# A change to a kernel

A Trainium2 kernel in raw Bass. Each change is traced through the code before it is run; then its result is given, and at the end why.

## The inputs

The reference program's inputs, by name, type and shape:

~~~text
x: float32 [8, 128, 512]
itok_B_3_7: int32 [8]
itok_Bx16_0_63: int32 [8, 16]
itok_B_207_1644: int32 [8]
L0_cond_A: float32 [8, 512, 16]
L0_cond_B: float32 [8, 16, 512]
L0_attn_weight_qkv: float32 [6144, 512]
L0_attn_weight_proj: float32 [512, 4096]
L0_cond2_Wq: float32 [4096, 512]
L0_cond2_Wk: float32 [1024, 512]
L0_cond2_Wv: float32 [1024, 512]
L0_cond2_Wo: float32 [512, 4096]
L0_cond2_q_norm_w: float32 [128]
L0_cond2_k_norm_w: float32 [128]
L0_cond2_k_cache: float32 [64, 32, 8, 128]
L0_cond2_v_cache: float32 [64, 32, 8, 128]
L0_ffn_W_base: float32 [512, 512]
L0_ffn_b_base: float32 [512]
L0_ffn_W_gate: float32 [8, 512]
L0_ffn_A: float32 [8, 16, 512]
L0_ffn_B: float32 [8, 512, 16]
~~~

## The kernel

This version passes the check below. Parts that the changes do not touch are left out, as marked.

~~~python
from contextlib import ExitStack
import numpy as np
import concourse.bass as bass
from concourse import mybir
F32 = mybir.dt.float32
F32R = mybir.dt.float32r
BF16 = mybir.dt.bfloat16
I32 = mybir.dt.int32
U32 = mybir.dt.uint32
ALU = mybir.AluOpType
ACT = mybir.ActivationFunctionType
AX = mybir.AxisListType
P = 128
N = 8
HID = 512
NC_ = HID // P
R = 16
G = 8
HG = 4
NH = G * HG
PAGE = 32
CACHED = 512
KC = CACHED // P
KEYS = CACHED + P
E = 8
SCALE = float(1.0 / np.sqrt(128.0))
EPS_RMS = 1e-6
NEG = -3.0e38
MASKED = -1.0e30
QW = HG * P
PW = QW + 2 * P
TILES_W = 10
def inverse_frequencies():
    return (np.float32(1.0) / np.power(np.float32(10000.0), np.arange(0, P, 2, dtype=np.float32) / np.float32(P))
            ).astype(np.float32)
def block_program(nc, x, ids_adapter, table_pages, cache_len, lora_a, lora_b, w_qkv, w_proj, wq, wk, wv, wo,
                  q_norm, k_norm, k_cache, v_cache, w_base, b_base, w_gate, ex_a, ex_b, out):
    KB = 1024
    base0 = (nc.sbuf_base + 63) // 64 * 64
    ctx = ExitStack()
    with ctx:
        def at(name, shape, dt, kb):
            return nc.alloc_sbuf_tensor_at(name, shape, dt, offset=base0 + int(kb * KB))
        def sem(name):
            return ctx.enter_context(nc.semaphore(name))
# ... lines 46 to 88 left out
        rope_b = at("rope_b", [P, HG + 1, P], F32, 120.5)
        kT_hi = at("kT_hi", [P, 2, KEYS], F32R, 123)
        kT_lo = at("kT_lo", [P, 2, KEYS], F32R, 128)
        wa_hi = at("wa_hi", [P, 2, NC_, PW], F32R, 136)
        wa_lo = at("wa_lo", [P, 2, NC_, PW], F32R, 160)
        wtile = at("wtile", [P, 2, HID], F32, 184)
        kraw = at("kraw", [P, 2, KC, P], F32, 188)
        vraw = at("vraw", [P, 2, KC, P], F32, 192)
        tab = at("tab", [P, 2, 4, P], F32, 196)
        mask = at("mask", [P, 2, KEYS], BF16, 200)
        v_hi = at("v_hi", [P, KC + 1, P], F32R, 202.5)
        v_lo = at("v_lo", [P, KC + 1, P], F32R, 133)
        wbraw = at("wbraw", [P, NC_, HID], F32, 136)
        earaw = at("earaw", [P, HID], F32, 144)
        gateraw = at("gateraw", [E, HID], F32, 146)
        ebraw = at("ebraw", [P, E, NC_, R], F32, 148)
        wbT = at("wbT", [P, NC_, HID], F32, 150)
        gaT = at("gaT", [P, NC_, P + E], F32, 158)
        ebT = at("ebT", [P, HID], F32, 161)
        yT = at("yT", [P, 2, NC_, P], F32, 163)
        hw = at("hw", [P, 2, E, R], F32, 167)
        hwT = at("hwT", [P, 2, P], F32, 168)
# ... lines 111 to 117 left out
        before = at("before", [P, E, E], F32, 182)
        ident = at("ident", [P, P], F32, 205)
        zl = at("zl", [P, N, R], F32, 205.5)
        SM = 206.0
# ... lines 122 to 127 left out
        ss = at("ss", [P, 2, HG + 1], F32, SM + 0.1875)
        ms = at("ms", [P, 2, HG + 1], F32, SM + 0.25)
        rs = at("rs", [P, 2, HG + 1], F32, SM + 0.3125)
# ... lines 131 to 134 left out
        halfs = at("halfs", [P, HG + 1], F32, SM + 0.5)
# ... lines 136 to 138 left out
        kvown = at("kvown", [P, 2, P], F32, SM + 0.8125)
# ... lines 140 to 142 left out
        ps_a = ctx.enter_context(nc.psum_tensor("ps_a", [P, 2 * HID], F32))
        ps_b = ctx.enter_context(nc.psum_tensor("ps_b", [P, 2 * HID], F32))
        ps_t = [ctx.enter_context(nc.psum_tensor(f"ps_t{i}", [P, HID], F32)) for i in range(2)]
        ps_q = ctx.enter_context(nc.psum_tensor("ps_q", [P, HID], F32))
        ps_o = ctx.enter_context(nc.psum_tensor("ps_o", [P, HID], F32))
        ps_s = [ps_a, ps_b]
        x2_d = nc.dram_tensor("x2_scratch", [N, P, HID], F32, kind="Internal").ap()
        tab_d = nc.dram_tensor("tab_scratch", [N, P, 4 * P], F32, kind="Internal").ap()
        mask_d = nc.dram_tensor("mask_scratch", [N, P, CACHED], BF16, kind="Internal").ap()
# ... lines 152 to 212 left out
        e_done = sem("e_done")
        r_done = sem("r_done")
        p_dve = sem("p_dve")
        p_act = sem("p_act")
        aq_full = sem("aq_full")
        akv_full = sem("akv_full")
        sq_done = sem("sq_done")
        st_pool = sem("st_pool")
        st_done = sem("st_done")
        ro_ab = sem("ro_ab")
        rq_done = sem("rq_done")
        kv_copied = sem("kv_copied")
        sqq_done = sem("sqq_done")
        smx0 = sem("smx0")
        rk_ab = sem("rk_ab")
        rk_done = sem("rk_done")
        vs_hi = sem("vs_hi")
        vs_lo = sem("vs_lo")
        vc_hi = sem("vc_hi")
# ... lines 232 to 258 left out
        W_FIRST = {0: 0, 1: 1, 2: 3, 3: 4, 4: 6, 5: 7, 6: 9}
        W_COUNT = {0: 1, 1: 2, 2: 1, 3: 2, 4: 1, 5: 2, 6: 1, 7: 0}
        PRO = TILES_W + 3
        def groups_of(n, last):
            w = [] if last else [f"W{W_FIRST[n] + i}" for i in range(W_COUNT[n])] if W_COUNT[n] else []
            nxt = not (last and n == N - 1)
            return w + ["K"] * nxt + ["D0", "D1", "D2"] + ["q"] * nxt + ["D3"] + ["k"] * nxt + ["DS"]
        PER_G = sum(len(groups_of(n, False)) for n in range(N))
        assert PER_G % 2 == 0
        def t_index(n, name, last):
            i = sum(len(groups_of(m, last)) for m in range(n)) + groups_of(n, last).index(name)
            return i, (PRO + i) % 2
        LATE_DMAS = 3 + E + 1
        TB_ALL = 32
        TB_ANGLES = 16
        PAIRS = [(s, tp) for s in range(N) for tp in range(s // 2 + 1)]
        def w_dst(wa, wo_t, wpar, t):
            one = bass.ds(wpar, 1)
            if t < 6:
                return wa[:, one, :, t * P:(t + 1) * P].rearrange("p a c m -> p (a c) m")
            return wo_t[:, one, :, (t - 6) * P:(t - 5) * P].rearrange("p a h m -> p (a h) m")
        def hi_lo_target(name, g, kpar1, lo):
            if name == "K":
                return (kT_hi, kT_lo)[lo][:, kpar1, 0:CACHED], HID
# ... lines 283 to 293 left out
        def wait_alone(eng, s, value):
            eng.wait_ge(s, value)
            eng.sem_inc(waits_alone, 1)
        block = ctx.enter_context(nc.Block())
        @block.sync
        def _(sp):
# ... lines 300 to 317 left out
            def load_weights(g, par):
                sp.dma_start(wraw[:, par, :, :],
                             w_qkv[bass.ds(g * 6 * P, 6 * P), :].rearrange("(t p) o -> p t o", p=P)
                             ).then_inc(wq_in[par], 16)
                sp.dma_start(wpraw[:, par, :, :],
                             w_proj[:, bass.ds(g * QW, QW)].rearrange("(t p) e -> p t e", p=P)
                             ).then_inc(wp_in[par], 16)
# ... lines 325 to 332 left out
            def load_tables(n, par):
                sp.dma_start(tab[:, par, :, :].rearrange("p a d -> p (a d)"), tab_d[n]).then_inc(tab_in[par], 16)
                sp.dma_start(mask[:, par, 0:CACHED], mask_d[n]).then_inc(tab_in[par], 16)
            def load_wtile(g, t, slot):
                if t < HG:
                    src = wq[bass.ds(g * QW + t * P, P), :]
                elif t == HG:
                    src = wk[bass.ds(g * P, P), :]
                elif t == HG + 1:
                    src = wv[bass.ds(g * P, P), :]
                else:
                    src = wo[(t - 6) * P:(t - 5) * P, bass.ds(g * QW, QW)]
                sp.dma_start(wtile[:, slot, :], src).then_inc(wt_in[slot], 16)
# ... lines 346 to 364 left out
            def step(g, n, last):
                J = g * N + n
# ... lines 367 to 404 left out
        def _(pool):
# ... lines 406 to 419 left out
            pool.affine_select(out=blockmask[:], in_=blockmask[:], compare_op=ALU.is_ge, fill=0.0, base=R - 1,
                               pattern=[[R, N]], channel_multiplier=-1).then_inc(bmask_ok, 1)
            pool.memset(halfs[:], -0.5).then_inc(iota_ok, 1)
            pool.memset(mask[:, :, CACHED:KEYS], 0.0).then_inc(iota_ok, 1)
            pool.wait_ge(pages_in, 16)
            pool.wait_ge(iota_ok, 5)
            for q in range(4):
                rows = slice(PAGE * q, PAGE * q + PAGE)
                pool.tensor_scalar(idx_a[rows, :], pages[rows, :].rearrange("p (m q) -> p m q", q=4)[:, :, q],
                                   float(PAGE * G), float(-PAGE * G * q), ALU.mult, ALU.add).then_inc(idx_ok, 1)
            pool.wait_ge(idx_ok, 4)
            pool.tensor_tensor(idx_a[:], idx_a[:], slot8[:].broadcast_to([P, N * KC]), ALU.add).then_inc(idx_ok, 1)
            pool.wait_ge(idx_ok, 5)
            def gather(rows_d, raw, arrived, idx, n, par):
                for c in range(KC):
                    k = n * KC + c
                    pool.indirect_dma_start(raw[:, par, c, :], None, rows_d,
                                            bass.IndirectOffsetOnAxis(idx[:, k:k + 1].bitcast(U32), 0)
                                            ).then_inc(arrived[par], 16)
            pool.wait_ge(tab_out, 32 * N)
            for n in range(2):
                gather(k_rows, kraw, kg_in, idx_a, n, n)
                gather(v_rows, vraw, vg_in, idx_a, n, n)
            def stats(J, par):
                wait_alone(pool, sq_done, J + 1)
                pool.tensor_scalar(ms[:, par, :], ss[:, par, :], 1.0 / P, EPS_RMS, ALU.mult, ALU.add
                                   ).then_inc(st_pool, 1)
                wait_alone(pool, st_pool, J * 2 + 1)
                pool.tensor_tensor(rs[:, par, :], ms[:, par, :], halfs[:], ALU.pow).then_inc(st_pool, 1)
                wait_alone(pool, st_pool, J * 2 + 2)
                pool.tensor_scalar(qs[:, par, :], rs[:, par, 0:HG], -SCALE, None, ALU.mult).then_inc(st_done, 1)
            stats(0, 0)
            for i in range(2):
                pool.wait_ge(x2_out[i], 16 * (N // 2))
            def step(g, n, last):
                J = g * N + n
                par = n % 2
                more = not (last and n >= N - 2)
                if n == 0 and not last:
                    pool.tensor_scalar(idx_b[:], idx_a[:], 1.0, None, ALU.add).then_inc(ix_ok, 1)
                    wait_alone(pool, ix_ok, g * 2 + 1)
                idx = idx_a if n < N - 2 else idx_b
# ... lines 462 to 496 left out
            for n in range(N):
                pool.wait_ge(x2r_in[n % 2], 16 * (n // 2 + 1))
                pool.tensor_tensor(x2r[:, n % 2, :], x2r[:, n % 2, :], bias_b[:], ALU.add).then_inc(x2b, 1)
        def mm3(pe, o, l_hi, l_lo, r_hi, r_lo, start, stop):
            pe.matmul(o, l_hi, r_lo, start=start, stop=False)
            pe.matmul(o, l_lo, r_hi, start=False, stop=False)
            return pe.matmul(o, l_hi, r_hi, start=False, stop=stop)
        @block.tensor
        def _(pe):
            pe.wait_ge(ident_ok, 2)
            for n in range(N):
                pe.wait_ge(x_in[n // 4], 16)
                if n >= 2:
                    pe.wait_ge(xt_act if n % 2 == 0 else xt_dve, n // 2)
                for c in range(NC_):
                    mm = pe.transpose(ps_t[n % 2][:, c * P:(c + 1) * P], xin[:, n, c * P:(c + 1) * P], ident[:])
# ... lines 513 to 535 left out
                def transposed(i, srcs):
                    pe.wait_ge(t2_done, t0 + i + 1)
                    for c, src in enumerate(srcs):
                        mm = pe.transpose(ps_t[i % 2][:, c * P:(c + 1) * P], src, ident[:])
                    return mm.then_inc(t2_full, 1)
                def w_group(t):
                    return transposed(t, [wraw[:, par, t, :].rearrange("p (o j) -> p o j", j=NC_)[:, :, j]
                                          for j in range(NC_)])
                def p_group(h):
                    return transposed(6 + h, [wpraw[:, par, ot, h * P:(h + 1) * P] for ot in range(NC_)])
                def fold(t):
                    pe.wait_ge(t2_done, t0 + t + 1 + 2)
                    for j in range(NC_):
                        mm = pe.matmul(ps_a[:, t * P:(t + 1) * P], wT[:, t, j, :], aall[:, :, j, :],
                                       start=(j == 0), stop=(j == NC_ - 1))
                    return mm
                def scores_s(s):
                    if s == 0:
                        pe.wait_ge(mix_done, g + 1)
                    pe.wait_ge(y_done, g * 8 + s + 1)
                    o = (ps_o if s % 2 == 0 else ps_q)[:, 0:HG * R * (s + 1)]
                    pe.matmul(o.rearrange("p (h m) -> p h m", h=HG), zlT[:, s, :], mix[:, :, 0:R * (s + 1)],
                              start=True, stop=True).then_inc(y_full, 1)
                def fold_out(h):
                    pe.wait_ge(t2_done, t0 + 6 + h + 1 + 2)
                    done = fv_act if h % 2 == 0 else fv_dve
                    pe.wait_ge(done, g * 2 + h // 2 + 1)
                    pe.matmul(ps_b[:, (h % 2) * HID:(h % 2 + 1) * HID], folded[:, 5, :], wpT[:, h, :],
                              start=True, stop=True).then_inc(fv_full, 1)
# ... lines 565 to 600 left out
            def z_transposes(k):
                pe.wait_ge(z_done, k + 1)
                for half in range(2):
                    if k >= 1:
                        pe.wait_ge(zt_done, 2 * (k - 1) + half + 1)
                    for i in range(4):
                        g = 4 * half + i
                        mm = pe.transpose(ps_t[half][:, i * P:(i + 1) * P],
                                          z_ring[:, k % 2, g * HG:(g + 1) * HG, :].rearrange("p h m -> p (h m)"),
                                          ident[:])
                    mm.then_inc(zt_full, 1)
            def z_products(k):
                s, tp = PAIRS[k]
                o = ps_o if s % 2 == 0 else ps_q
                if tp == 0 and s >= 2:
                    pe.wait_ge(out2_done, s - 1)
                for g in range(G):
                    if g % 4 == 0:
                        pe.wait_ge(zt_done, 2 * k + g // 4 + 1)
                    mm = pe.matmul(o[:, :], zT_ring[:, k % 2, g, :], fold_v[:, tp, g, :],
                                   start=(tp == 0 and g == 0), stop=(tp == s // 2 and g == G - 1))
                if tp == s // 2:
                    mm.then_inc(out2_full, 1)
            def x2_transposes(s):
                pe.wait_ge(out2_done, s + 1)
                if s >= 2:
                    pe.wait_ge(x2t_lo, s - 1)
                for c in range(NC_):
                    mm = pe.transpose(ps_b[:, (s % 2) * HID + c * P:(s % 2) * HID + (c + 1) * P],
                                      x2sb[:, s % 2, c * P:(c + 1) * P], ident[:])
                mm.then_inc(x2t_full, 1)
# ... lines 632 to 641 left out
            def transposed(idx, bank, outs_ins):
                pe.wait_ge(t_lo, idx + 1)
                for o, i in outs_ins:
                    mm = pe.transpose(ps_t[bank][:, o * P:(o + 1) * P], i, ident[:])
                return mm.then_inc(t_full, 1)
            def w_tile(idx, bank, t, arrivals):
                pe.wait_ge(wt_in[t % 2], arrivals)
                transposed(idx, bank, [(c, wtile[:, t % 2, c * P:(c + 1) * P]) for c in range(NC_)])
            def k_group(idx, bank, g, n):
                pe.wait_ge(kg_in[n % 2], (g * 4 + n // 2 + 1) * 64)
                transposed(idx, bank, [(c, kraw[:, n % 2, c, :]) for c in range(KC)])
            def project_q(n, wpar, cs):
                for c in cs:
                    wh, wl = (w[:, bass.ds(wpar, 1), c, 0:QW].rearrange("p a m -> p (a m)") for w in (wa_hi, wa_lo))
                    mm = mm3(pe, ps_q[:, :], x2T_hi[:, c, n, :], x2T_lo[:, c, n, :], wh, wl, c == 0, c == NC_ - 1)
                if cs[-1] == NC_ - 1:
                    mm.then_inc(aq_full, 1)
            def project_kv(n, wpar):
                for c in range(NC_):
                    wh, wl = (w[:, bass.ds(wpar, 1), c, QW:PW].rearrange("p a m -> p (a m)") for w in (wa_hi, wa_lo))
                    mm = mm3(pe, ps_o[:, 0:2 * P], x2T_hi[:, c, n, :], x2T_lo[:, c, n, :], wh, wl,
                             c == 0, c == NC_ - 1)
                mm.then_inc(akv_full, 1)
# ... lines 665 to 676 left out
            def values(cs, own_group, last_head_group):
                for c in cs:
                    if c == 0:
                        pe.wait_ge(t_lo, last_head_group + 1 + 2)
                    if c == KC:
                        pe.wait_ge(t_lo, own_group + 1 + 2)
                    mm = mm3(pe, ps_o[:, :], v_hi[:, c, :], v_lo[:, c, :], pT_hi[:, c, :], pT_lo[:, c, :],
                             c == 0, c == KC)
                if cs[-1] == KC:
                    mm.then_inc(pv_full, 1)
            def out_proj(wpar, heads):
                for h in heads:
                    wh, wl = (w[:, bass.ds(wpar, 1), h, :].rearrange("p a m -> p (a m)") for w in (wo_hi, wo_lo))
                    mm = mm3(pe, ps_o[:, :], oT_hi[:, h, :], oT_lo[:, h, :], wh, wl, h == 0, h == HG - 1)
                if heads[-1] == HG - 1:
                    mm.then_inc(f_full, 1)
            def step(g, n, first, last):
                J = g * N + n
# ... lines 695 to 703 left out
                def idx(name):
                    i, bank = t_index(n, name, last)
                    return base + i, bank
                def scores(h):
                    pe.wait_ge(s_read, J * 4 + h + 1)
                    s, q = ps_s[h % 2], slice(h * P, (h + 1) * P)
                    mm3(pe, s[:, 0:CACHED], qT_hi[:, q], qT_lo[:, q], kT_hi[:, par, 0:CACHED],
                        kT_lo[:, par, 0:CACHED], True, True)
                    mm3(pe, s[:, CACHED:KEYS], qT_hi[:, q], qT_lo[:, q], kT_hi[:, par, CACHED:KEYS],
                        kT_lo[:, par, CACHED:KEYS], True, True).then_inc(s_full, 1)
                def probs_group(h):
                    pe.wait_ge(p_dve if h < 2 else p_act, J * 2 + h % 2 + 1)
                    transposed(*idx(f"D{h}"), [(c, sm[:, h, c * P:(c + 1) * P]) for c in range(KC)])
                pe.wait_ge(t_lo, start + (2 if first else 1))
                scores(0)
                scores(1)
                for name in names:
                    if name[0] == "W":
                        t = int(name[1:])
                        w_tile(*idx(name), t, (g + 1) * (16 * TILES_W // 2) + 16 * (t // 2 + 1))
                if not first:
                    pe.wait_ge(f_done, J)
                    pe.wait_ge(vc_lo, J)
                    values(range(KC + 1), start - 1, start - 3)
                if nxt:
                    k_group(*idx("K"), g + (n == N - 1), n1)
                    pe.wait_ge(rq_done, J + 1)
                    pe.wait_ge(sq_done, J + 1)
                    if n == N - 1:
                        pe.wait_ge(t_lo, base + t_index(6, "W9", last)[0] + 1 + 2)
                    project_q(n1, wpar1, [0, 1])
                probs_group(0)
                scores(2)
                if nxt:
                    project_q(n1, wpar1, [2, 3])
                probs_group(1)
                scores(3)
# ... lines 741 to 746 left out
                if not first:
                    if nxt:
                        pe.wait_ge(kv_copied, J + 2)
                    out_proj(wpar0, [0])
                if nxt:
                    pe.wait_ge(rq_done, J + 2)
                    transposed(*idx("q"), [(h, rope_a[:, h, :]) for h in range(HG)])
                if not first:
                    out_proj(wpar0, [1])
                probs_group(3)
                if not first:
                    out_proj(wpar0, [2])
                if nxt:
                    pe.wait_ge(rk_done, J + 2)
                    transposed(*idx("k"), [(0, rope_a[:, HG, :])])
                if not first:
                    out_proj(wpar0, [3])
                transposed(*idx("DS"), [(h, sm[:, h, CACHED:KEYS]) for h in range(HG)])
            for n in range(N):
                step(0, n, True, False)
            with pe.Fori(1, G - 1) as g:
# ... lines 768 to 779 left out
            def late(i, outs_ins, k=P, m=P):
                if i >= 2:
                    pe.wait_ge(lt_done, i - 1)
                for o, src in outs_ins:
                    mm = pe.transpose(ps_t[i % 2][0:m, o * P:o * P + k], src, ident[0:k, 0:k])
                mm.then_inc(lt_full, 1)
# ... lines 786 to 793 left out
            def y_transposes(n):
                if n >= 2:
                    pe.wait_ge(yt_done, n - 1)
                for c in range(NC_):
                    mm = pe.transpose(ps_t[n % 2][:, c * P:(c + 1) * P], y[:, n, c * P:(c + 1) * P], ident[:])
                mm.then_inc(yt_full, 1)
            def base_and_gate(n):
                pe.wait_ge(yt_done, n + 1)
                if n >= 2:
                    pe.wait_ge(fin_done, n - 1)
                    pe.wait_ge(hw_done, n - 1)
                for c in range(NC_):
                    pe.matmul(ps_b[:, (n % 2) * HID:(n % 2) * HID + P + E], yT[:, n % 2, c, :], gaT[:, c, :],
                              start=(c == 0), stop=(c == NC_ - 1)).then_inc(g_full, 1)
                for c in range(NC_):
                    pe.matmul(ps_a[:, (n % 2) * HID:(n % 2 + 1) * HID], yT[:, n % 2, c, :], wbT[:, c, :],
                              start=(c == 0), stop=False)
            def experts(n):
                pe.wait_ge(hw_done, n + 1)
                if n >= 1:
                    pe.wait_ge(ht_done, n)
                pe.transpose(ps_q[:, 0:P], hw[:, n % 2, :, :].rearrange("p e r -> p (e r)"), ident[:]
                             ).then_inc(ht_full, 1)
                pe.wait_ge(ht_done, n + 1)
                pe.matmul(ps_a[:, (n % 2) * HID:(n % 2 + 1) * HID], hwT[:, n % 2, :], ebT[:, :],
                          start=False, stop=True).then_inc(d_full, 1)
# ... lines 820 to 828 left out
        def _(act):
# ... lines 830 to 836 left out
            def part_a(gp, par):
                g = gp * 2 + par
                def copy_group(i):
                    act.wait_ge(t2_full, g * 10 + i + 1)
                    if i < 6:
                        dst, src = wT[:, i, :, :], ps_t[i % 2][:, :].rearrange("p (c b) -> p c b", c=NC_)
                    else:
                        dst, src = wpT[:, i - 6, :], ps_t[i % 2][:, :]
                    act.activation(dst, src, ACT.Copy).then_inc(t2_done, 1)
                def fold_v_copy(h):
                    act.wait_ge(fv_full, g * 4 + h + 1)
                    for tp in range(4):
                        ins = act.activation(
                            fold_v[2 * R * h:2 * R * h + 2 * R, tp, bass.ds(g, 1), :].rearrange("p a m -> p (a m)"),
                            ps_b[2 * R * tp:2 * R * tp + 2 * R, (h % 2) * HID:(h % 2 + 1) * HID], ACT.Copy)
                    ins.then_inc(fv_act, 1)
                for i in range(8):
                    copy_group(i)
# ... lines 855 to 868 left out
            def zt_copy(k):
                for half in range(2):
                    act.wait_ge(zt_full, 2 * k + half + 1)
                    if k >= 2 and half == 0:
                        pass
                    act.activation(zT_ring[:, k % 2, 4 * half:4 * half + 4, :].rearrange("p g m -> p (g m)"),
                                   ps_t[half][:, :], ACT.Copy).then_inc(zt_done, 1)
            def x2_hi(s):
                act.wait_ge(x2t_full, s + 1)
                act.activation(x2T_hi[:, :, s, :],
                               ps_b[:, (s % 2) * HID:(s % 2 + 1) * HID].rearrange("p (c b) -> p c b", c=NC_),
                               ACT.Copy).then_inc(x2t_hi, 1)
            for k in range(len(PAIRS)):
                zt_copy(k)
# ... lines 883 to 888 left out
                    act.activation(cos_t[:], cos_t[:], ACT.Sin).then_inc(sin_ok, 1)
            x2_hi(N - 2)
            x2_hi(N - 1)
            def copy_hi(idx, bank, dst, width=HID):
                act.wait_ge(t_full, idx + 1)
                src = ps_t[bank][:, 0:width]
                if len(dst.shape) == 3:
                    src = src.rearrange("p (c m) -> p c m", c=dst.shape[1])
                act.activation(dst, src, ACT.Copy).then_inc(t_hi, 1)
            def squares(J, heads):
                if heads[0] < HG:
                    act.wait_ge(aq_full, J + 1)
                else:
                    act.wait_ge(akv_full, J + 1)
                    act.activation(kvown[:, :, :].rearrange("p a d -> p (a d)"), ps_o[:, 0:2 * P], ACT.Copy
                                   ).then_inc(kv_copied, 1)
                    act.wait_ge(kv_copied, J + 1)
                for h in heads:
                    src = ps_q[:, h * P:(h + 1) * P] if h < HG else kvown[:, 0, :]
                    ins = act.activation(rope_b[:, h, :], src, ACT.Square, accum_out=ss_of(J)[:, h:h + 1])
                ins.then_inc(sq_done if heads[0] == HG else sqq_done, 1)
            ss_par = [0]
            def ss_of(J):
                return ss[:, ss_par[0], :]
            for t in range(TILES_W):
                copy_hi(t, t % 2, w_dst(wa_hi, wo_hi, 0, t))
            squares(0, range(HG))
            squares(0, [HG])
            copy_hi(TILES_W, TILES_W % 2, kT_hi[:, 0, 0:CACHED])
            copy_hi(TILES_W + 1, (TILES_W + 1) % 2, qT_hi[:, :])
            copy_hi(TILES_W + 2, TILES_W % 2, kT_hi[:, 0, CACHED:KEYS], P)
            def output_hi(count):
                act.wait_ge(pv_full, count + 1)
                act.activation(oT_hi[:, :, :].rearrange("p h m -> p (h m)"), ps_o[:, :], ACT.Copy).then_inc(o_hi, 1)
            def step(g, n, first, last):
                first = first and n == 0
                J = g * N + n
# ... lines 926 to 928 left out
                kpar1 = 1 - n % 2
                def group(name):
                    i, bank = t_index(n, name, last)
                    dst, width = hi_lo_target(name, g, kpar1, 0)
                    copy_hi(base + i, bank, dst, width)
                def exponentials(h):
                    act.wait_ge(s_read, J * 4 + h + 1 + 2)
                    act.activation(sm[:, h, :], sm[:, h, :], ACT.Exp, bias=mn[:, h:h + 1], scale=-1.0,
                                   accum_out=den[:, h:h + 1]).then_inc(e_done, 1)
                def own_v_hi():
                    act.wait_ge(kv_copied, J + 1)
                    act.wait_ge(pv_full, J + 1)
                    act.activation(v_hi[:, KC, :], kvown[:, 1, :], ACT.Copy).then_inc(vs_hi, 1)
                def normalise(h):
                    act.wait_ge(r_done, J * 4 + h + 1)
                    act.activation(sm[:, h, :], sm[:, h, :], ACT.Copy, scale=rd[:, h:h + 1]).then_inc(p_act, 1)
                w = [m for m in names if m[0] == "W"]
                exponentials(0)
# ... lines 947 to 949 left out
                if len(w) > 1:
                    group(w[1])
                if not first:
                    output_hi(J)
                own_v_hi()
                if nxt:
                    group("K")
                group("D0")
                exponentials(2)
                ss_par[0] = 1 - n % 2
                if nxt:
                    squares(J + 1, range(HG))
                group("D1")
                normalise(2)
                exponentials(3)
                if nxt:
                    squares(J + 1, [HG])
                group("D2")
                normalise(3)
                if nxt:
                    group("q")
                group("D3")
                if nxt:
                    group("k")
                group("DS")
            for n in range(N):
                step(0, n, True, False)
            with act.Fori(1, G - 1) as g:
                for n in range(N):
# ... lines 979 to 982 left out
            for i in range(7):
# ... lines 984 to 992 left out
                else:
                    dst = ebT[:, :].rearrange("p (o j) -> p j o", j=NC_)
                    src = b[:, :].rearrange("p (j o) -> p j o", j=NC_)
                act.activation(dst, src, ACT.Copy).then_inc(lt_done, 1)
            def y_copy(n):
                act.wait_ge(yt_full, n + 1)
                if n >= 2:
                    act.wait_ge(g_full, NC_ * (n - 1))
                    act.wait_ge(ht_full, n - 1)
                act.activation(yT[:, n % 2, :, :].rearrange("p c m -> p (c m)"), ps_t[n % 2][:, :], ACT.Copy
                               ).then_inc(yt_done, 1)
            def gate_exp(n):
                act.wait_ge(gm, n + 1)
                act.activation(routes[:, n % 2, 0, :], ps_b[:, (n % 2) * HID + P:(n % 2) * HID + P + E], ACT.Exp,
                               bias=route1[:, n % 2, 0:1], accum_out=route1[:, n % 2, 1:2]).then_inc(ge, 1)
            def hw_copy(n):
                act.wait_ge(ht_full, n + 1)
                act.activation(hwT[:, n % 2, :], ps_q[:, 0:P], ACT.Copy).then_inc(ht_done, 1)
            y_copy(0)
            for n in range(N):
# ... lines 1013 to 1019 left out
        def _(dve):
# ... lines 1021 to 1024 left out
            dve.wait_ge(bt_full, 1)
            dve.tensor_copy(bselT[:, :, :].rearrange("p c m -> p (c m)"), ps_q[:, :]).then_inc(bt_done, 1)
            dve.memset(score[:], NEG).then_inc(smx0, 1)
            dve.wait_ge(bmask_ok, 3)
# ... lines 1029 to 1042 left out
                def scores_s(s):
                    w = R * (s + 1)
                    dve.wait_ge(y_full, g * 8 + s + 1)
                    dve.wait_ge(y_red, g * 8 + s + 1)
                    src = (ps_o if s % 2 == 0 else ps_q)[:, 0:HG * w].rearrange("p (h m) -> p h m", h=HG)
                    zz = zl[:, 0:s + 1, :].rearrange("p n r -> p (n r)").unsqueeze(1).broadcast_to([P, HG, w])
                    dve.tensor_tensor(prod[:, s % 2, :, 0:w], src, zz, ALU.mult).then_inc(y_done, 1)
                def sums_s(s):
                    dve.wait_ge(y_done, g * 8 + s + 1 + 2)
                    dve.tensor_reduce(score[:, s, bass.ds(g * HG, HG), 0:s + 1],
                                      prod[:, s % 2, :, 0:R * (s + 1)].rearrange("p h (t r) -> p h t r", r=R),
                                      AX.X, ALU.add).then_inc(y_red, 1)
                def fold_v_copy(h):
                    dve.wait_ge(fv_full, g * 4 + h + 1)
                    for tp in range(4):
                        ins = dve.tensor_copy(
                            fold_v[2 * R * h:2 * R * h + 2 * R, tp, bass.ds(g, 1), :].rearrange("p a m -> p (a m)"),
                            ps_b[2 * R * tp:2 * R * tp + 2 * R, (h % 2) * HID:(h % 2 + 1) * HID])
                    ins.then_inc(fv_dve, 1)
# ... lines 1062 to 1099 left out
            def z_pair(k):
                s, tp = PAIRS[k]
                dve.wait_ge(prob, s // 4 + 1)
                if k >= 2:
                    dve.wait_ge(zt_full, 2 * (k - 1))
                pr = score[:, s, :, 2 * tp:2 * tp + 2].unsqueeze(3).broadcast_to([P, NH, 2, R])
                zz = zl[:, 2 * tp:2 * tp + 2, :].unsqueeze(1).broadcast_to([P, NH, 2, R])
                dve.tensor_tensor(z_ring[:, k % 2, :, :].rearrange("p h (t r) -> p h t r", r=R), pr, zz, ALU.mult
                                  ).then_inc(z_done, 1)
            def x2_sum(s):
                dve.wait_ge(out2_full, s + 1)
                dve.wait_ge(xres_in[s % 2], 16 * (s // 2 + 1))
                if s >= 2:
                    dve.wait_ge(x2_out[s % 2], 16 * (s // 2))
                    dve.wait_ge(x2t_full, s - 1)
                dve.tensor_tensor(x2sb[:, s % 2, :], ps_o[:, :] if s % 2 == 0 else ps_q[:, :],
                                  xres[:, s % 2, :], ALU.add).then_inc(out2_done, 1)
            def x2_low(s):
                dve.wait_ge(x2t_hi, s + 1)
                dve.tensor_tensor(x2T_lo[:, :, s, :],
                                  ps_b[:, (s % 2) * HID:(s % 2 + 1) * HID].rearrange("p (c b) -> p c b", c=NC_),
                                  x2T_hi[:, :, s, :].bitcast(F32), ALU.subtract).then_inc(x2t_lo, 1)
            def angles():
# ... lines 1123 to 1136 left out
                for dst, quarter in ((sin_t, 0.0), (cos_t, 0.25)):
# ... lines 1138 to 1144 left out
                    dve.scalar_tensor_tensor(out=turns2[:], in0=turns[:], scalar=-c1, in1=theta[:],
                                             op0=ALU.mult, op1=ALU.add).then_inc(tb, 1)
                    dve.wait_ge(tb, i + 4)
                    dve.scalar_tensor_tensor(out=dst[:], in0=turns[:], scalar=-c2, in1=turns2[:],
                                             op0=ALU.mult, op1=ALU.add).then_inc(tb, 1)
                    dve.wait_ge(tb, i + 5)
                    i += 5
                dve.tensor_scalar(cos_t[:], cos_t[:], float(np.pi / 2), None, ALU.add).then_inc(tb, 1)
                dve.wait_ge(tb, i + 1)
                for dst in (sin_t, cos_t):
                    dve.tensor_scalar(dst[:], dst[:], 3.1415925, -3.1415925, ALU.min, ALU.max).then_inc(tb, 1)
                assert i + 3 == TB_ANGLES
            def tables():
                dve.wait_ge(sin_ok, 2)
                for which, w in ((0, qn_b), (2, kn_b)):
# ... lines 1160 to 1163 left out
                    dve.scalar_tensor_tensor(out=tabs[:, :, which + 1, 0:64], in0=sin_t[:], scalar=-1.0,
                                             in1=w[:, 64:128].unsqueeze(1).broadcast_to([P, N, 64]),
                                             op0=ALU.mult, op1=ALU.mult).then_inc(tb, 1)
                    dve.tensor_tensor(tabs[:, :, which + 1, 64:128], sin_t[:],
                                      w[:, 0:64].unsqueeze(1).broadcast_to([P, N, 64]), ALU.mult).then_inc(tb, 1)
                for n in range(N):
                    dve.tensor_scalar(maskall[:, n, :], keyidx[:], len_f[:, n:n + 1], MASKED, ALU.is_ge, ALU.mult
# ... lines 1171 to 1194 left out
            dve.sem_inc(t_lo, 2)
            dve.sem_inc(s_read, 2)
            dve.sem_inc(f_done, 1)
            def copy_lo(idx, bank, hi, lo, width=HID):
                dve.wait_ge(t_hi, idx + 1)
                src = ps_t[bank][:, 0:width]
                if len(hi.shape) == 3:
                    src = src.rearrange("p (c m) -> p c m", c=hi.shape[1])
                dve.tensor_tensor(lo, src, hi.bitcast(F32), ALU.subtract).then_inc(t_lo, 1)
            def rope_q(J, par):
                q = ps_q[:, :].rearrange("p (h d) -> p h d", h=HG)
                dve.wait_ge(aq_full, J + 1)
                dve.wait_ge(tab_in[par], tab_count(J, par))
                dve.wait_ge(sqq_done, J + 1)
                ta = tab[:, par, 0, :].unsqueeze(1).broadcast_to([P, HG, P])
                dve.tensor_tensor(rope_a[:, 0:HG, :], q, ta, ALU.mult).then_inc(ro_ab, 1)
                for half in range(2):
                    a, b = 64 * half, 64 * (1 - half)
                    ins = dve.tensor_tensor(rope_b[:, 0:HG, a:a + 64], q[:, :, b:b + 64],
                                            tab[:, par, 1, a:a + 64].unsqueeze(1).broadcast_to([P, HG, 64]), ALU.mult)
                    ins.then_inc(ro_ab, 1)
                dve.wait_ge(ro_ab, (J + 1) * 3)
                dve.tensor_tensor(rope_a[:, 0:HG, :], rope_a[:, 0:HG, :], rope_b[:, 0:HG, :], ALU.add
                                  ).then_inc(rq_done, 1)
            def rope_k(J, par):
                k = kvown[:, 0, :]
                dve.wait_ge(st_done, J + 1)
                r = rs[:, par, HG:HG + 1]
                dve.scalar_tensor_tensor(out=rope_a[:, HG, :], in0=k, scalar=r, in1=tab[:, par, 2, :],
                                         op0=ALU.mult, op1=ALU.mult).then_inc(rk_ab, 1)
                for half in range(2):
                    a, b = 64 * half, 64 * (1 - half)
                    dve.scalar_tensor_tensor(out=rope_b[:, HG, a:a + 64], in0=k[:, b:b + 64], scalar=r,
                                             in1=tab[:, par, 3, a:a + 64], op0=ALU.mult, op1=ALU.mult
                                             ).then_inc(rk_ab, 1)
                dve.wait_ge(rk_ab, (J + 1) * 3)
                dve.tensor_tensor(rope_a[:, HG, :], rope_a[:, HG, :], rope_b[:, HG, :], ALU.add).then_inc(rk_done, 1)
            tab_g = [0, 0]
            def tab_count(J, par):
                g, n = tab_g
                return (g * 4 + n // 2 + 1) * 32
            for t in range(TILES_W):
                copy_lo(t, t % 2, w_dst(wa_hi, wo_hi, 0, t), w_dst(wa_lo, wo_lo, 0, t))
            rope_q(0, 0)
            rope_k(0, 0)
            copy_lo(TILES_W, TILES_W % 2, kT_hi[:, 0, 0:CACHED], kT_lo[:, 0, 0:CACHED])
            copy_lo(TILES_W + 1, (TILES_W + 1) % 2, qT_hi[:, :], qT_lo[:, :])
            copy_lo(TILES_W + 2, TILES_W % 2, kT_hi[:, 0, CACHED:KEYS], kT_lo[:, 0, CACHED:KEYS], P)
            def output_lo(count):
                dve.wait_ge(o_hi, count)
                dve.tensor_tensor(oT_lo[:, :, :].rearrange("p h m -> p (h m)"), ps_o[:, :],
                                  oT_hi[:, :, :].rearrange("p h m -> p (h m)").bitcast(F32), ALU.subtract
                                  ).then_inc(o_lo, 1)
            def add_output(count, m):
                dve.wait_ge(f_full, count)
                dve.tensor_tensor(y[:, m, :], ps_o[:, :], y[:, m, :], ALU.add).then_inc(f_done, 1)
            def step(g, n, first, last):
                J = g * N + n
# ... lines 1253 to 1256 left out
                w = [m for m in names if m[0] == "W"]
                def group(name):
                    i, bank = t_index(n, name, last)
                    hi, width = hi_lo_target(name, g, 1 - par, 0)
                    lo, _ = hi_lo_target(name, g, 1 - par, 1)
                    copy_lo(base + i, bank, hi, lo, width)
                def least(h):
                    wait_alone(dve, s_full, J * 4 + h + 1)
                    if h == 0:
                        wait_alone(dve, st_done, J + 1)
                        wait_alone(dve, tab_in[par], (g * 4 + n // 2 + 1) * 32)
                    dve.tensor_tensor_reduce(out=sm[:, h, :], in0=ps_s[h % 2][:, 0:KEYS], in1=mask[:, par, :],
                                             scale=qs[:, par, h:h + 1], scalar=3.0e38, op0=ALU.add, op1=ALU.min,
                                             accum_out=mn[:, h:h + 1]).then_inc(s_read, 1)
                def reciprocal(h):
                    dve.wait_ge(e_done, J * 4 + h + 1)
                    dve.reciprocal(rd[:, h:h + 1], den[:, h:h + 1]).then_inc(r_done, 1)
                def normalise(h):
                    reciprocal(h)
                    dve.wait_ge(r_done, J * 4 + h + 1)
                    dve.tensor_scalar(sm[:, h, :], sm[:, h, :], rd[:, h:h + 1], None, ALU.mult).then_inc(p_dve, 1)
                if not (first and n < 2):
                    add_output(J - 1, (n - 2) % N)
# ... lines 1280 to 1287 left out
                if not (first and n < 1):
                    output_lo(J)
                dve.wait_ge(vs_hi, J + 1)
                dve.tensor_tensor(v_lo[:, KC, :], kvown[:, 1, :], v_hi[:, KC, :].bitcast(F32), ALU.subtract
                                  ).then_inc(vs_lo, 1)
                if nxt:
                    group("K")
                group("D0")
                least(2)
                reciprocal(2)
                group("D1")
                least(3)
                tab_g[:] = [g + (n == N - 1), (n + 1) % N]
                if nxt:
                    rope_q(J + 1, 1 - par)
                reciprocal(3)
                group("D2")
                if nxt:
                    rope_k(J + 1, 1 - par)
                    group("q")
                group("D3")
                if nxt:
                    group("k")
                group("DS")
            for n in range(N):
                step(0, n, True, False)
            with dve.Fori(1, G - 1) as g:
                for n in range(N):
                    step(g, n, False, False)
# ... lines 1317 to 1322 left out
            RT = 11
            def route(n):
# ... lines 1325 to 1330 left out
                def after_last():
                    dve.wait_ge(rt, c[0])
                def chained(ins):
                    c[0] += 1
                    ins.then_inc(rt, 1)
                dve.wait_ge(g_full, NC_ * (n + 1))
                dve.tensor_reduce(neg_max, g_ps[:, P:P + E], AX.X, ALU.max, negate=True).then_inc(gm, 1)
# ... lines 1338 to 1364 left out
                dve.scalar_tensor_tensor(out=hw[:, i, :, :], in0=g_ps[:, 0:P].rearrange("p (e r) -> p e r", r=R),
                                         scalar=inv, in1=wgt.unsqueeze(2).broadcast_to([P, E, R]),
                                         op0=ALU.mult, op1=ALU.mult).then_inc(hw_done, 1)
            def finish(n):
                dve.wait_ge(d_full, n + 1)
                dve.wait_ge(x2b, n + 1)
                if n >= 2:
                    dve.wait_ge(fin_out[n % 2], 16 * (n // 2))
                dve.tensor_tensor(fin[:, n % 2, :], ps_a[:, (n % 2) * HID:(n % 2 + 1) * HID], x2r[:, n % 2, :],
                                  ALU.add).then_inc(fin_done, 1)
# ... lines 1375 to 1379 left out
_INS = ['x', 'itok_B_3_7', 'itok_Bx16_0_63', 'itok_B_207_1644', 'L0_cond_A', 'L0_cond_B', 'L0_attn_weight_qkv',
# ... lines 1381 to 1383 left out
_OUTS = [((8, 128, 512), 'float32')]
def kernel(**inputs):
# ... lines 1386 to 1391 left out
    for name in _INS:
        a = _np.ascontiguousarray(inputs[name])
        arrays[f"in_{name}_dram"] = a
        args.append(nc.dram_tensor(f"in_{name}_dram", a.shape, _mybir.dt.from_np(a.dtype), kind="ExternalInput").ap())
    for i, (shape, dtype) in enumerate(_OUTS):
        dt = _mybir.dt.from_np(_np.dtype(dtype))
        args.append(nc.dram_tensor(f"out_{i}_dram", shape, dt, kind="ExternalOutput").ap())
# ... lines 1399 to 1403 left out
~~~

## The check

Each version is built for the chip and then run in the instruction-level simulator with its race detector on. The run must end, and the outputs must be finite and agree with the reference within bounds. A version can fail by a data race, a semaphore race, a deadlock, NaN or inf, wrong values, a read of memory that it has not written, or a refusal by the build. The simulator fills memory that was never written with NaN and refuses most reads of bytes that still belong to an earlier tile.

## Change 1, to the kernel above

~~~diff
--- before.py
+++ after.py
@@ -98,6 +98,7 @@
         mask = at("mask", [P, 2, KEYS], BF16, 200)
         v_hi = at("v_hi", [P, KC + 1, P], F32R, 202.5)
         v_lo = at("v_lo", [P, KC + 1, P], F32R, 133)
+        squares = at("squares", [P, P], F32, 135.5)
         wbraw = at("wbraw", [P, NC_, HID], F32, 136)
         earaw = at("earaw", [P, HID], F32, 144)
         gateraw = at("gateraw", [E, HID], F32, 146)
@@ -219,6 +220,7 @@
         sq_done = sem("sq_done")
         st_pool = sem("st_pool")
         st_done = sem("st_done")
+        rms_k = sem("rms_k")
         ro_ab = sem("ro_ab")
         rq_done = sem("rq_done")
         kv_copied = sem("kv_copied")
@@ -442,11 +444,16 @@
                 gather(v_rows, vraw, vg_in, idx_a, n, n)
             def stats(J, par):
                 wait_alone(pool, sq_done, J + 1)
-                pool.tensor_scalar(ms[:, par, :], ss[:, par, :], 1.0 / P, EPS_RMS, ALU.mult, ALU.add
+                pool.tensor_scalar(ms[:, par, HG:], ss[:, par, HG:], 1.0 / P, EPS_RMS, ALU.mult, ALU.add
                                    ).then_inc(st_pool, 1)
-                wait_alone(pool, st_pool, J * 2 + 1)
-                pool.tensor_tensor(rs[:, par, :], ms[:, par, :], halfs[:], ALU.pow).then_inc(st_pool, 1)
-                wait_alone(pool, st_pool, J * 2 + 2)
+                wait_alone(pool, st_pool, J * 3 + 1)
+                pool.tensor_tensor(rs[:, par, HG:], ms[:, par, HG:], halfs[:, HG:], ALU.pow).then_inc(rms_k, 1)
+                wait_alone(pool, sqq_done, (J + 1) * HG + 1)
+                pool.tensor_scalar(ms[:, par, 0:HG], ss[:, par, 0:HG], 1.0 / P, EPS_RMS, ALU.mult, ALU.add
+                                   ).then_inc(st_pool, 1)
+                wait_alone(pool, st_pool, J * 3 + 2)
+                pool.tensor_tensor(rs[:, par, 0:HG], ms[:, par, 0:HG], halfs[:, 0:HG], ALU.pow).then_inc(st_pool, 1)
+                wait_alone(pool, st_pool, J * 3 + 3)
                 pool.tensor_scalar(qs[:, par, :], rs[:, par, 0:HG], -SCALE, None, ALU.mult).then_inc(st_done, 1)
             stats(0, 0)
             for i in range(2):
@@ -728,7 +735,7 @@
                 if nxt:
                     k_group(*idx("K"), g + (n == N - 1), n1)
                     pe.wait_ge(rq_done, J + 1)
-                    pe.wait_ge(sq_done, J + 1)
+                    pe.wait_ge(sqq_done, (J + 1) * HG + 1)
                     if n == N - 1:
                         pe.wait_ge(t_lo, base + t_index(6, "W9", last)[0] + 1 + 2)
                     project_q(n1, wpar1, [0, 1])
@@ -753,9 +760,8 @@
                     transposed(*idx("q"), [(h, rope_a[:, h, :]) for h in range(HG)])
                 if not first:
                     out_proj(wpar0, [1])
+                    out_proj(wpar0, [2])
                 probs_group(3)
-                if not first:
-                    out_proj(wpar0, [2])
                 if nxt:
                     pe.wait_ge(rk_done, J + 2)
                     transposed(*idx("k"), [(0, rope_a[:, HG, :])])
@@ -895,25 +901,27 @@
                 if len(dst.shape) == 3:
                     src = src.rearrange("p (c m) -> p c m", c=dst.shape[1])
                 act.activation(dst, src, ACT.Copy).then_inc(t_hi, 1)
-            def squares(J, heads):
-                if heads[0] < HG:
-                    act.wait_ge(aq_full, J + 1)
-                else:
-                    act.wait_ge(akv_full, J + 1)
-                    act.activation(kvown[:, :, :].rearrange("p a d -> p (a d)"), ps_o[:, 0:2 * P], ACT.Copy
-                                   ).then_inc(kv_copied, 1)
-                    act.wait_ge(kv_copied, J + 1)
+            def copy_kv(J):
+                act.wait_ge(akv_full, J + 1)
+                act.activation(kvown[:, :, :].rearrange("p a d -> p (a d)"), ps_o[:, 0:2 * P], ACT.Copy
+                               ).then_inc(kv_copied, 1)
+            def square_k(J, par):
+                act.wait_ge(kv_copied, J + 1)
+                act.activation(rope_b[:, HG, :], kvown[:, 0, :], ACT.Square, accum_out=ss[:, par, HG:HG + 1]
+                               ).then_inc(sq_done, 1)
+            def squares_q(J, par, heads=range(HG)):
                 for h in heads:
-                    src = ps_q[:, h * P:(h + 1) * P] if h < HG else kvown[:, 0, :]
-                    ins = act.activation(rope_b[:, h, :], src, ACT.Square, accum_out=ss_of(J)[:, h:h + 1])
-                ins.then_inc(sq_done if heads[0] == HG else sqq_done, 1)
-            ss_par = [0]
-            def ss_of(J):
-                return ss[:, ss_par[0], :]
+                    if h == 0:
+                        act.wait_ge(ro_ab, (J + 1) * 3)
+                    act.wait_ge(sqq_done, J * HG + h + 1)
+                    act.activation(squares[:], ps_q[:, h * P:(h + 1) * P], ACT.Square, accum_out=ss[:, par, h:h + 1]
+                                   ).then_inc(sqq_done, 1)
+            act.sem_inc(sqq_done, 1)
             for t in range(TILES_W):
                 copy_hi(t, t % 2, w_dst(wa_hi, wo_hi, 0, t))
-            squares(0, range(HG))
-            squares(0, [HG])
+            copy_kv(0)
+            square_k(0, 0)
+            squares_q(0, 0)
             copy_hi(TILES_W, TILES_W % 2, kT_hi[:, 0, 0:CACHED])
             copy_hi(TILES_W + 1, (TILES_W + 1) % 2, qT_hi[:, :])
             copy_hi(TILES_W + 2, TILES_W % 2, kT_hi[:, 0, CACHED:KEYS], P)
@@ -956,16 +964,17 @@
                     group("K")
                 group("D0")
                 exponentials(2)
-                ss_par[0] = 1 - n % 2
-                if nxt:
-                    squares(J + 1, range(HG))
                 group("D1")
                 normalise(2)
+                if nxt:
+                    copy_kv(J + 1)
                 exponentials(3)
-                if nxt:
-                    squares(J + 1, [HG])
                 group("D2")
+                if nxt:
+                    square_k(J + 1, kpar1)
                 normalise(3)
+                if nxt:
+                    squares_q(J + 1, kpar1)
                 if nxt:
                     group("q")
                 group("D3")
@@ -1201,11 +1210,10 @@
                 if len(hi.shape) == 3:
                     src = src.rearrange("p (c m) -> p c m", c=hi.shape[1])
                 dve.tensor_tensor(lo, src, hi.bitcast(F32), ALU.subtract).then_inc(t_lo, 1)
-            def rope_q(J, par):
+            def rope_q_parts(J, par):
                 q = ps_q[:, :].rearrange("p (h d) -> p h d", h=HG)
                 dve.wait_ge(aq_full, J + 1)
                 dve.wait_ge(tab_in[par], tab_count(J, par))
-                dve.wait_ge(sqq_done, J + 1)
                 ta = tab[:, par, 0, :].unsqueeze(1).broadcast_to([P, HG, P])
                 dve.tensor_tensor(rope_a[:, 0:HG, :], q, ta, ALU.mult).then_inc(ro_ab, 1)
                 for half in range(2):
@@ -1213,12 +1221,13 @@
                     ins = dve.tensor_tensor(rope_b[:, 0:HG, a:a + 64], q[:, :, b:b + 64],
                                             tab[:, par, 1, a:a + 64].unsqueeze(1).broadcast_to([P, HG, 64]), ALU.mult)
                     ins.then_inc(ro_ab, 1)
+            def rope_q(J):
                 dve.wait_ge(ro_ab, (J + 1) * 3)
                 dve.tensor_tensor(rope_a[:, 0:HG, :], rope_a[:, 0:HG, :], rope_b[:, 0:HG, :], ALU.add
                                   ).then_inc(rq_done, 1)
             def rope_k(J, par):
                 k = kvown[:, 0, :]
-                dve.wait_ge(st_done, J + 1)
+                dve.wait_ge(rms_k, J + 1)
                 r = rs[:, par, HG:HG + 1]
                 dve.scalar_tensor_tensor(out=rope_a[:, HG, :], in0=k, scalar=r, in1=tab[:, par, 2, :],
                                          op0=ALU.mult, op1=ALU.mult).then_inc(rk_ab, 1)
@@ -1235,7 +1244,8 @@
                 return (g * 4 + n // 2 + 1) * 32
             for t in range(TILES_W):
                 copy_lo(t, t % 2, w_dst(wa_hi, wo_hi, 0, t), w_dst(wa_lo, wo_lo, 0, t))
-            rope_q(0, 0)
+            rope_q_parts(0, 0)
+            rope_q(0)
             rope_k(0, 0)
             copy_lo(TILES_W, TILES_W % 2, kT_hi[:, 0, 0:CACHED], kT_lo[:, 0, 0:CACHED])
             copy_lo(TILES_W + 1, (TILES_W + 1) % 2, qT_hi[:, :], qT_lo[:, :])
@@ -1294,17 +1304,19 @@
                     group("K")
                 group("D0")
                 least(2)
+                tab_g[:] = [g + (n == N - 1), (n + 1) % N]
+                if nxt:
+                    rope_q_parts(J + 1, 1 - par)
                 reciprocal(2)
                 group("D1")
                 least(3)
-                tab_g[:] = [g + (n == N - 1), (n + 1) % N]
-                if nxt:
-                    rope_q(J + 1, 1 - par)
+                if nxt:
+                    rope_q(J + 1)
+                group("D2")
                 reciprocal(3)
-                group("D2")
-                if nxt:
+                if nxt:
+                    group("q")
                     rope_k(J + 1, 1 - par)
-                    group("q")
                 group("D3")
                 if nxt:
                     group("k")
~~~

### Trace

1. Hunks in order.
 - New buffer `squares`, [P,P] F32 at 135.5 KiB.
 - New semaphore `rms_k`.
 - `stats` is split: the key column first (`rms_k`), then the four query columns. `st_pool` now counts three per J.
 - PE: `project_q` is gated by `sqq_done` at (J+1)*HG+1 in place of `sq_done`.
 - PE: `out_proj(wpar0, [2])` moves ahead of `probs_group(3)`.
 - ACT: `squares` becomes `copy_kv`, `square_k`, `squares_q`; `sqq_done` starts at 1 and counts four per J.
 - ACT step order: `copy_kv` after `normalise(2)`, `square_k` after D2, `squares_q` after `normalise(3)`.
 - DVE: `rope_q` is split into parts and sum. The parts move after `least(2)`, the sum after `least(3)`; `reciprocal(3)` follows D2; `rope_k` waits on `rms_k` and follows `group("q")`.

2. Space for `squares`. `v_lo` is 5*128*4 = 2560 bytes from 133 KiB, so it ends at 135.5. `squares` is 512 bytes per partition and ends at 136, where `wa_hi` and `wbraw` start. `kT_lo` is 5120 bytes from 128, ending at 133. No printed buffer overlaps. Earlier-phase buffers in lines 46 to 88 are left out, so reuse of those bytes from an earlier phase cannot be judged. The old function name `squares` no longer exists in the ACT block, and every printed call to it is replaced.

3. Counts on `sqq_done`. `act.sem_inc(sqq_done, 1)` gives 1. For J=0, h=0 waits 1, h=1 waits 2, h=3 waits 4; the total becomes 5. Pool waits (0+1)*4+1 = 5. For J=1, h=0 waits 5, and the end is 9. For J=63, the end is 257 and Pool waits 257. Each Square writes all of `squares` only after its predecessor's increment, so the repeated writes are ordered by completion. All increments come from ACT in one chain, so each threshold has one meaning.

4. Counts in `stats`. At J=0 the key `ms` write raises `st_pool` to 1 and the wait is 1; the key pow raises `rms_k` to 1. The query `ms` write gives 2, wait 2; the query pow gives 3, wait 3; then `qs` raises `st_done`. At J=1 the waits are 4, 5, 6, matching. Columns HG: and 0:HG are disjoint, and every slice stays [P,1] or [P,4] on the same partitions. `halfs[:, HG:]` is filled by the memset of all of `halfs`, and `iota_ok` was awaited at 5. Both pow operands are SBUF, as GpSimd needs.

5. Is `ss` written before each read? Column HG comes from `square_k`, which increments `sq_done`; columns 0:HG come from `squares_q`, which reaches (J+1)*HG+1. Pool waits on each before its read. For reuse of a parity, `square_k(J+2)` runs in step J+1 after `exponentials(3)`, hence after that step's `least`. DVE's `least(0)` of step J already waited for `st_done` J+1, so the older Pool reads are over.

6. Bank of `ps_q`. The Trainium skill's PSUM page says that two engines on the same bank and quadrant collide, even two reads. The DVE parts wait `aq_full` J+1 and read `ps_q`; the first ACT square waits `act.wait_ge(ro_ab, (J + 1) * 3)`, so all three DVE parts are complete. `rope_q` itself reads only `rope_a` and `rope_b`. PE's next overwrite waits `rq_done` J+1 and `sqq_done` (J+1)*HG+1, covering both readers. At J=0: parts reach 3, squares take `sqq_done` to 5, and PE in step 0 waits 1 and 5 before writing token 1.

7. Was the dropped `dve.wait_ge(sqq_done, J + 1)` still needed? It ordered ACT's scratch writes to `rope_b[:, 0:HG]` before DVE's. ACT now writes only `rope_b[:, HG, :]`, and `rope_k` touches that after `rms_k`, which follows `sq_done`. The opposite hazard, `square_k(J+1)` over `rope_k(J)`'s read, is ordered in step J-1: `rk_done` gates PE's "k" transposes, whose `t_full` ACT awaits in `group("k")`. The first trip depends on the left-out PE prologue for the same link.

8. Rewriting `rope_a[:, 0:HG]` earlier in the step. Its previous reader is the "q" transpose of step J-1; DVE's own `group("q")` waited `t_hi`, which follows that `t_full`. For `rope_b`, the sum of J precedes `rq_done`, then those transposes, then `t_hi` back to DVE. Same-engine order alone is not relied on.

9. `kvown` is overwritten sooner. Readers of token J are `own_v_hi`, earlier on ACT with its result `vs_hi` awaited by DVE; the `v_lo` subtraction on DVE; `square_k(J)` on ACT, whose `sq_done` Pool awaits before the `rms_k` that `rope_k(J)` waits on; and `rope_k(J)`. DVE runs the `v_lo` subtraction before `group("D0")` and `least(2)`; `exponentials(2)` on ACT waits for `least(2)`, ahead of `copy_kv(J+1)`. The VectorE page describes its queue as strict FIFO with a pipeline that empties between ops, so that completed `least(2)` lies behind the subtraction. `rope_k(J)` is behind `rk_done`.

10. Deadlock, middle step. DVE's parts after `least(2)` need `aq_full` J+2. PE produces it after D0, `scores(2)` and `project_q [2,3]`. `scores(2)` needs `s_read` 4J+3, and the initial 2 plus `least(0)` meets that. D0 needs `p_dve`, from `normalise(0)`, whose place in the step is partly left out but ahead of this region. So the parts do not wait on later DVE work, and `tab_g` moves with them, so the table count is for J+1. ACT's D1 then needs PE D1, which needs no DVE item after the parts except through `t_lo`: D1 asks for groups through K only.

11. ACT's chain. `normalise(2)` needs `reciprocal(2)`, issued after the parts. `copy_kv` needs `akv_full`; the `project_kv` call sits in left-out lines 741 to 746. If D2's transpose precedes it, D2 needs `p_act` from `normalise(2)`, already ahead of `copy_kv`; if not, PE has reached it after `scores(3)`. `scores(3)` needs `least(1)`. `exponentials(3)` needs `least(3)`, and DVE reaches that after D1. Next, ACT D2 lets DVE finish D2 and issue `reciprocal(3)`, which releases `normalise(3)`. No cycle.

12. Tail of the step. `squares_q` needs only `ro_ab`, already met. ACT "q" needs PE's `rq_done` J+2, from the sum before DVE's D2. DVE "q" follows ACT "q", then `rope_k` needs `rms_k`, which Pool issues before it waits for the query squares. PE's D3 needs `p_act` J*2+2 and D2's low part; PE's "k" needs `rk_done`, and "q" done. All precede. Pool's step body is partly left out; from the printed `stats`, the longer wait holds nothing this step's tail needs.

13. `out_proj [2]` earlier. It continues the `ps_o` group between heads 1 and 3, with `start` only at h=0; `probs_group(3)` writes `ps_t`, another bank. The accumulation order is unchanged. On the last token no `nxt` work is issued, and `least(0)` at J=63 waits `st_done` 64, which includes the last squares.

14. Weighing. Values are the same formulas, with counts matching on first, middle and last trips. The riskiest new access is ACT's late read of `ps_q`: `ro_ab` orders it against DVE, and PE's wait on `sqq_done` (J+1)*HG+1 orders it against the overwrite. Residual doubt lies in the left-out buffer placements and the PE and Pool lines. The forecast is a pass.

Verdict before the run: it passes the check (chance of passing: 84 in 100).

### Result

The version passed the check.

## Why change 1 passed

A near version failed with a data race:

~~~text
PsumBankConflict: PSUM bank conflict (core 0): Activation READ(ps_q) and the earlier DVE READ(ps_q) both use PSUM bank 6, partitions 0-31, and nothing orders them: the earlier instruction is DVE instruction #301 and engine Activation is only synchronized with DVE instructions through #298.
Prior Instruction I-9255 : DVE TensorTensor out=[dt.float32@rope_b_92_set+64:[[640, 128], [128, 4], [1, 64]]] in=[dt.float32@ps_q_set:[[512, 128], [128, 4], [1, 64]], dt.float32@tab_100_set+192:[[1024, 128], [0, 4], [1, 64]]] op=AluOpType.mult  update:S[ro_ab]++1
[cut]
~~~

From that version to this one:

~~~diff
--- before.py
+++ after.py
@@ -913,5 +913,5 @@
                 for h in heads:
                     if h == 0:
-                        act.wait_ge(aq_full, J + 1)
+                        act.wait_ge(ro_ab, (J + 1) * 3)
                     act.wait_ge(sqq_done, J * HG + h + 1)
                     act.activation(squares[:], ps_q[:, h * P:(h + 1) * P], ACT.Square, accum_out=ss[:, par, h:h + 1]
~~~

The easiest place to break was the shared read of `ps_q`. `rope_q_parts` lost its `dve.wait_ge(sqq_done, J + 1)`, and both DVE and ACT now read the bank after the same PE increment, `aq_full`. What separates them is `act.wait_ge(ro_ab, (J + 1) * 3)` before the first square: three increments per token, so for J=0 the count 3 means all three multiplies have finished.

The near version had `act.wait_ge(aq_full, J + 1)` there. Its message names an Activation read of `ps_q` against DVE #301, with ACT synchronized only through #298. The printed instruction writes `rope_b` at +64 and reads `tab` at +192, which is the `half` = 1 multiply, the last of the three parts.

The rule that two reads of one bank and quadrant conflict comes from the message; the Trainium skill's PSUM page states it too, with read-read collisions measured on trn2. On the other side PE overwrites the bank only after `pe.wait_ge(rq_done, J + 1)` and `pe.wait_ge(sqq_done, (J + 1) * HG + 1)`, which cover both readers. In the kernel before the change, DVE's wait on `sqq_done` made the same separation in the opposite order. Chip behaviour: not run.

The trace in hindsight. The forecast was right, and step 6 decided it.

Step 9 is false in "The VectorE page describes its queue as strict FIFO": that page does not say so; the TensorE and PSUM pages do. The VectorE page also warns that its DRAIN is no data-visibility fence and that a next op "that is not held starts earlier".

Step 12 is false in "`squares_q` needs only `ro_ab`": each head also has `act.wait_ge(sqq_done, J * HG + h + 1)`, met by the initial 1 and ACT's own squares.

Recounted, steps 3, 4, 10 and 13 stand, 257 and `st_done` 64 included. Steps 2, 7, 10, 11 and 12 leaned partly on left-out lines. The pass settles their doubts about placement, prologue and deadlock for the simulator run only.

To carry over. When a change drops the wait that ordered two engines' reads of one PSUM bank, check that the second reader waits for the first reader's last increment, not merely for the matmul that filled the bank.
